# A change to a kernel

A Trainium2 kernel in Tile. Each change is traced through the code before it is run; then its result is given, and at the end why.

## The inputs

The reference program's inputs, by name, type and shape:

~~~text
x: float32 [32, 112, 256]
ctx_1024: float32 [32, 375, 256]
L0_attn_W_qkv: float32 [256, 768]
L0_attn_W_out: float32 [256, 256]
L0_xattn_Wq: float32 [256, 256]
L0_xattn_Wkv: float32 [256, 512]
L0_xattn_Wo: float32 [256, 256]
L0_xattn_rel_bias: float32 [32, 16]
L0_ffn_router_w: float32 [8, 256]
L0_ffn_gate_w: float32 [8, 256, 512]
L0_ffn_gate_b: float32 [8, 512]
L0_ffn_up_w: float32 [8, 256, 512]
L0_ffn_up_b: float32 [8, 512]
L0_ffn_down_w: float32 [8, 512, 256]
L0_ffn_down_b: float32 [8, 256]
~~~

## The kernel

This version passes the check below. Parts that the changes do not touch are left out, as marked.

~~~python
from contextlib import ExitStack
from functools import partial
import numpy as np
import concourse.bass as bass
import concourse.tile as tile
from concourse import mybir
from concourse.masks import make_identity
from concourse._compat import with_exitstack
F32 = mybir.dt.float32
I32 = mybir.dt.int32
AF = mybir.ActivationFunctionType
ALU = mybir.AluOpType
AX = mybir.AxisListType
PSUM = bass.MemoryType.PSUM
DRAM = bass.MemoryType.DRAM
B, S, D = 32, 112, 256
H, DH = 16, 16
K = 375
WINDOW = 64
NBUCKET = 32
E, FF = 8, 512
P = 128
GB = 4
NG = B // GB
GT = GB * S
KC = 125
NKC = K // KC
NC2 = D // P
NFC = FF // P
NREL = S + K - 1
MASKED = -1.0e30
FAR = 3.0e38
EPS = 1e-5
NX = 5
NWARM = 24
LAG = 4
CAP = B * S
EARLY = 6
NFIRST = 10
NPAIR = 14
NHALF = 15
NTAIL = 3
NT = NPAIR + NHALF
NB = 2 * NPAIR + NHALF
TOK = B * S
ROW = D + 1 + E
NONE = E * CAP
IN_ORDER = {mybir.EngineType.PE, mybir.EngineType.DVE, mybir.EngineType.Activation}
FILLS = 28
WROW = NC2 * FF * 2 + NFC * D + 2 * NFC
def _bucket(rel):
    n = abs(rel)
    starts = (12, 16, 23, 32, 46, 64, 91)
    b = n if n < 8 else 8 + sum(n >= s for s in starts)
    return b + (16 if rel > 0 else 0)
def _one_hot_buckets():
    t = np.zeros((NBUCKET, NREL), np.float32)
    for j in range(NREL):
        t[_bucket(K - 1 - j), j] = 1.0
    return t
def _head_parity():
    odd = (np.arange(P) // DH) % 2
    return np.stack([1 - odd, odd], 1).astype(np.float32)
# ... lines 64 to 81 left out
):
    nc = tc.nc
    const = ctx.enter_context(tc.tile_pool(name="const", bufs=1))
    resid = ctx.enter_context(tc.tile_pool(name="resid", bufs=1))
    slots = ctx.enter_context(tc.tile_pool(name="slots", bufs=1, space=DRAM))
    xs = {}
    taken = resid.tile([P, E], F32, name="taken")
    xslots = slots.tile([NONE + 1, ROW], F32, name="xslots")
    def load_x(g):
        xs[g] = resid.tile([S, GB, D], F32, tag="x", name=f"x{g}", bufs=NX)
        nc.sync.dma_start(xs[g], x[g * GB:(g + 1) * GB].rearrange("b s d -> s b d"))
    load_x(0)
    ident = const.tile([P, P], F32, name="ident")
    make_identity(nc, ident)
    par = const.tile([P, 2], F32, name="par")
    nc.sync.dma_start(par, parity)
    loose = {}
    def pool_order():
        traced = nc.cur_bb.bb.instructions
        mark, before_these, these, group = traced[-1], [], [], None
        def queue():
            nonlocal mark, before_these, these, group
            k = len(traced)
            while traced[k - 1] is not mark:
                k -= 1
            mark = traced[-1]
            for ins in traced[k:]:
                if ins.engine != mybir.EngineType.Pool:
                    continue
                own = loose.get(ins.name)
                if own is None or own != group:
                    before_these, these, group = these or before_these, [], own
                these.append(ins)
                for other in before_these:
                    tc.add_manual_dep(
# ... lines 117 to 119 left out
                        ),
                        reason="order",
                    )
        return queue
    keep = ctx.enter_context(tc.tile_pool(name="keep", bufs=1))
    small = ctx.enter_context(tc.tile_pool(name="small", bufs=3))
    dram = ctx.enter_context(tc.tile_pool(name="dram", bufs=1, space=DRAM))
    ps_sc = ctx.enter_context(tc.tile_pool(name="ps_sc", bufs=4, space=PSUM))
    ps_tr = ctx.enter_context(tc.tile_pool(name="ps_tr", bufs=2, space=PSUM))
    ps_pj = ctx.enter_context(tc.tile_pool(name="ps_pj", bufs=2, space=PSUM))
    def whole(name, shape, pattern, base=0, channel=0):
        i = keep.tile(shape, I32, tag="whole", name=f"{name}_i")
        nc.gpsimd.iota(i, pattern=pattern, base=base, channel_multiplier=channel)
        f = keep.tile(shape, F32, name=name)
        nc.gpsimd.tensor_copy(f, i)
        return f
    def over(v, shape, axis):
        return v.unsqueeze(axis).to_broadcast(shape)
    def row_of(ap):
        return bass.IndirectOffsetOnAxis(ap=ap, axis=0)
    with ExitStack() as att, ExitStack() as own_att:
        wpool = att.enter_context(tc.tile_pool(name="wpool", bufs=1))
        one = att.enter_context(tc.tile_pool(name="one", bufs=1))
        two = att.enter_context(tc.tile_pool(name="two", bufs=2))
        selfp = own_att.enter_context(tc.tile_pool(name="selfp", bufs=1, side="right"))
        def weight(name, ap, n, pool=wpool):
            t = pool.tile([P, NC2, n], F32, tag=name, name=name)
            nc.sync.dma_start(t, ap.rearrange("(c p) n -> p c n", p=P))
            return t
        w_qkv_sb = weight("w_qkv_sb", w_qkv, 3 * D, selfp)
        w_out_sb = weight("w_out_sb", w_out, D, selfp)
        hot = two.tile([NBUCKET, NREL], F32, tag="ct", name="hot")
        nc.sync.dma_start(hot, one_hot)
        rb = wpool.tile([NBUCKET, H], F32, name="rb")
# ... lines 154 to 157 left out
        rw_sb = keep.tile([P, NC2, 32], F32, name="rw_sb")
        db_sb = keep.tile([64, D], F32, name="db_sb")
        gates_sb = keep.tile([S, 2, 2, 32], F32, name="gates_sb")
# ... lines 161 to 167 left out
        neghalf = keep.tile([S, GB], F32, name="neghalf")
        nc.gpsimd.memset(neghalf, -0.5)
        normed = {}
        def first_norm():
            xg = xs[0]
            st = small.tile([S, GB, nc.vector.BN_STATS_DIM], F32, tag="st", name="st_first")
            mv = small.tile([S, GB, nc.vector.BN_AGGR_DIM], F32, tag="mv", name="mv_first")
            rstd = small.tile([S, GB], F32, tag="rstd", name="rstd_first")
            shift = small.tile([S, GB], F32, tag="shift", name="shift_first")
            xn = selfp.tile([S, GB, D], F32, tag="xn", name="xn_first")
# ... lines 178 to 201 left out
        warm = ps_pj.tile([P, P], F32, tag="pj", name="warm")
# ... lines 203 to 205 left out
        wmask = selfp.tile([S, S], F32, name="wmask")
# ... lines 207 to 215 left out
        before = keep.tile([S, E, E], F32, name="before")
# ... lines 217 to 221 left out
        earlier = keep.tile([S, S], F32, name="earlier")
# ... lines 223 to 227 left out
        ones = keep.tile([S, P], F32, name="ones")
# ... lines 229 to 231 left out
        zeros = wpool.tile([P, ROW], F32, name="zeros")
# ... lines 233 to 237 left out
        bias = wpool.tile([S, H, K], F32, name="bias")
        def spread_bias():
            vps = ps_pj.tile([P, 512], F32, tag="pj", name="vps")
            nc.tensor.matmul(vps[:H, :NREL], rb, hot, start=True, stop=True)
            by_rel = two.tile([H, NREL], F32, tag="ct", name="by_rel")
            nc.vector.tensor_copy(by_rel, vps[:H, :NREL])
            by_rel_d = dram.tile([H, NREL], F32, name="by_rel_d")
# ... lines 245 to 253 left out
        def follow(ins, others, reason):
            for other in others:
                tc.add_manual_dep(
                    ins, other.name,
                    mybir.DependencyInfo(mybir.DependencyClass.Sync, mybir.DependencyReason.DATA),
                    reason=reason,
                )
        def padded(name, rows, n, pool=wpool):
            t = pool.tile([rows, n, H, 2 * DH], F32, name=name)
            nc.gpsimd.memset(t, 0.0)
            nc.gpsimd.memset(t[:, :, :, DH:DH + 1], 1.0)
            return t
        v_self = padded("v_self", S, GB, selfp)
        outs = [one.tile([P, 2, 2, NC2, P], F32, name=f"outs{i}") for i in range(2)]
# ... lines 268 to 271 left out
        def norm(g, n, b2):
            xg = xs[g]
            if b2 == 0:
                normed[g, n] = (
                    small.tile([S, GB, nc.vector.BN_STATS_DIM], F32, tag="st", name=f"st{g}_{n}"),
                    small.tile([S, GB, nc.vector.BN_AGGR_DIM], F32, tag="mv", name=f"mv{g}_{n}"),
# ... lines 278 to 284 left out
            rstd = small.tile([S, GB], F32, tag="rstd", name=f"rstd{g}_{n}")
            shift = small.tile([S, GB], F32, tag="shift", name=f"shift{g}_{n}")
# ... lines 287 to 291 left out
        def scale(g, n, b2):
            if b2 == 0:
                tag, width = ("xr", ROW) if n == 3 else ("xn", D)
                pool = keep if n == 3 else selfp
                xn = pool.tile([S, GB, width], F32, tag=tag, name=f"xn{g}_{n}")
                normed[g, n] = xn, *normed[g, n]
# ... lines 298 to 305 left out
        def norm_t(g, n, c):
            if c == 0:
                normed[g, n].append(keep.tile([P, NC2, GT], F32, tag="xnT", name=f"xnT{g}_{n}"))
            xn, xnT = normed[g, n]
            tp = ps_pj.tile([P, GB, S], F32, tag="pj", name=f"tp{g}_{n}_{c}")
            for b in range(GB):
                nc.tensor.transpose(tp[:, b, :], xn[:, b, c * P:(c + 1) * P], ident[:S, :S])
            nc.scalar.copy(xnT[:, c, :], tp.rearrange("p b s -> p (b s)"))
        def project(ps, w, xT):
            for k in range(NC2):
                nc.tensor.matmul(ps, w[:, k, :], xT[:, k, :], start=(k == 0), stop=(k == NC2 - 1))
        def by_parity(dst, ps, at_once=False):
            nc.scalar.mul(dst[:, 0, :], ps, par[:, 0:1])
            if at_once:
                nc.vector.tensor_scalar(dst[:, 1, :], ps, par[:, 1:2], None, op0=ALU.mult)
            else:
                nc.scalar.mul(dst[:, 1, :], ps, par[:, 1:2])
        def self_q(g, c):
            q = selfp.tile([P, GT], F32, tag=f"q_self{c}", name=f"q_self{g}_{c}")
            ps = ps_pj.tile([P, GT], F32, tag="pj", name=f"qps{g}_{c}")
            project(ps, w_qkv_sb[:, :, c * P:(c + 1) * P], normed[g, 1][1])
            nc.scalar.mul(q, ps, DH ** -0.5)
            self_in[g, c] = [q]
        def self_k(g, c):
            k = selfp.tile([P, 2, GT], F32, tag=f"k_self{c}", name=f"k_self{g}_{c}")
            ps = ps_pj.tile([P, GT], F32, tag="pj", name=f"kps{g}_{c}")
            project(ps, w_qkv_sb[:, :, D + c * P:D + (c + 1) * P], normed[g, 1][1])
            by_parity(k, ps, g == 0)
            self_in[g, c].append(k)
        def heads(v):
            return v.rearrange("q (h d) -> q h d", d=DH)
        def self_v(g, b2):
            xnT = normed[g, 1][1]
            ps = ps_pj.tile([S, 2, D], F32, tag="pj", name=f"vps{g}_{b2}")
# ... lines 340 to 350 left out
        def cross_queries(g, c):
            if c == 0:
                cross_q[g] = two.tile([P, NC2, 2, GT], F32, tag="q_cross", name=f"q_cross{g}")
            ps = ps_pj.tile([P, GT], F32, tag="pj", name=f"q2ps{g}_{c}")
            project(ps, wq_sb[:, :, c * P:(c + 1) * P], normed[g, 2][1])
            by_parity(cross_q[g][:, c], ps, g == 0)
        def load_context(g, b):
            ct = two.tile([P, NC2, K], F32, tag="ct", name=f"ct{g}_{b}")
            nc.sync.dma_start(ct, ctx_t[g * GB + b].rearrange("(c p) k -> p c k", p=P))
            keys[g, b] = [ct]
        def cross_k(g, b, c):
            if c == 0:
                keys[g, b].append(two.tile([P, NC2, K], F32, tag="kT", name=f"kT{g}_{b}"))
            ct, kT = keys[g, b]
            ps = ps_pj.tile([P, K], F32, tag="pj", name=f"k2ps{g}_{b}_{c}")
            project(ps, wkv_sb[:, :, c * P:(c + 1) * P], ct)
            nc.scalar.copy(kT[:, c, :], ps)
        def cross_v(g, b, js):
            ct = keys[g, b][0]
            ps = ps_pj.tile([KC, len(js), D], F32, tag="pj", name=f"v2ps{g}_{b}_{js[0]}")
# ... lines 371 to 380 left out
        def scores(cross, selfs):
            name = "_".join(str(v) for part in (cross or (), *selfs) for v in part)
            w = two.tile([S, 4, K + S], F32, tag="w", name=f"w{name}", bufs=3)
            low = small.tile([S, 3, 4], F32, tag="low", name=f"low{name}")
            at = K if cross else 0
            sc = [ps_sc.tile([S, 512], F32, tag="sc", name=f"sc{name}_{r}") for r in range(4)]
            if cross:
# ... lines 388 to 396 left out
            if selfs:
                g, b, s = selfs[0]
                c, p = divmod(s, 2)
                n, at_b = len(selfs), slice(b * S, (b + 1) * S)
                q, k = self_in[g, c]
                for r in range(4):
                    rows = slice(32 * r, 32 * r + 32)
                    nc.tensor.matmul(
                        sc[r][:, at:at + n * S].rearrange("q (p k) -> q p k", p=n),
                        q[rows, at_b], k[rows, p:p + n, at_b], start=True, stop=True,
                    )
            spans = []
            if cross:
                spans.append((0, K))
            spans += [(at + i * S, at + (i + 1) * S) for i in range(len(selfs))]
            for r in range(4):
                for i, (lo, hi) in enumerate(spans):
                    if cross and i == 0:
                        c, p = divmod(cross[2], 2)
                        add = bias[:, 8 * c + 2 * r + p, :]
                    else:
                        add = wmask
                    nc.vector.tensor_tensor_reduce(
# ... lines 420 to 429 left out
        def weigh(cross, selfs, j, w):
            n = NKC if cross else 0
            if j == 0:
                name = "_".join(str(v) for part in (cross or (), *selfs) for v in part)
                wT = two.tile([KC, NKC + 1, 4, S], F32, tag="wT", name=f"wT{name}", bufs=3)
                if cross:
                    turned["c", *cross] = wT, 0
                for i, part in enumerate(selfs):
                    turned["s", *part] = wT, n + i
            wT, _ = turned[("c", *cross) if cross else ("s", *selfs[0])]
            lo, m = (j * KC, KC) if j < n else (n * KC + (j - n) * S, S)
            kind = "c" if j < n else "s"
            tp = ps_tr.tile([KC, 4, S], F32, tag="tr", name=f"{kind}tr{wT.name}_{j}")
            for r in range(4):
                nc.tensor.transpose(tp[:m, r, :], w[:, r, lo:lo + m], ident[:S, :S])
            nc.scalar.activation(wT[:m, j], tp[:m], AF.Exp, scale=-1.0)
        def average(half, cross, own):
            sides = [("c", cross)] * bool(cross) + [("s", own)] * bool(own)
            av = ps_pj.tile(
                [P, len(sides), 2, S], F32, tag="pj",
                name="av" + "_".join(f"{k}{g}_{b}_{half}" for k, (g, b) in sides),
            )
            if half == 0:
                avs[cross, own] = outs.pop(0)
                outs.append(avs[cross, own])
            for i, (k, (g, b)) in enumerate(sides):
                for p in range(2):
                    wT, first = turned.pop((k, g, b, 2 * half + p))
                    n = NKC if k == "c" else 1
                    for j in range(n):
                        for r in range(4):
                            h = 8 * half + 2 * r + p
                            if k == "c":
                                v, x = v_cross[b % 2][:, j, h, :], wT[:, j, r, :]
                            else:
                                v, x = v_self[:, b, h, :], wT[:S, first, r, :]
                            nc.tensor.matmul(
                                av[32 * r:32 * r + 32, i, p, :], v, x,
                                start=(j == 0), stop=(j == n - 1),
                            )
            nc.scalar.copy(avs[cross, own][:, :len(sides), :, half, :S], av)
        queries = {}
        def divide(cross, own):
            out_t, n = avs[cross, own], bool(cross) + bool(own)
            by_q = one.tile([P, 2, 2, 8, 2 * DH], F32, tag="by_q", name=f"by_q{len(queries)}")
            flat = by_q[:, :n].rearrange("q i p m d -> q (i p m) d")
# ... lines 476 to 479 left out
            tot = small.tile([P, 32], F32, tag="tot_av", name=f"tot_av{len(queries)}")
# ... lines 481 to 484 left out
            )
            queries[cross, own] = by_q
        def turn(cross, own):
            out_t, by_q, n = avs[cross, own], queries[cross, own], bool(cross) + bool(own)
            for i in range(n):
                nc.vector.transpose(
                    out_t[:, i, 0].rearrange("q c k -> q (c k)"),
                    by_q[:, i, :, :, 0:DH].rearrange("q p m d -> q m p d"),
                )
        def attended(cross, own):
            oT = avs.pop((cross, own))
            sides = [(cross, wo_sb)] * bool(cross) + [(own, w_out_sb)] * bool(own)
            name = "_".join(f"{g}_{b}" for (g, b), _ in sides)
            ps = ps_pj.tile([S, len(sides), D], F32, tag="pj", name=f"ops{name}")
# ... lines 499 to 509 left out
        def logits(g):
            xnT = normed[g, 3][1]
            ps = ps_pj.tile([P, S], F32, tag="pj", name=f"lgps{g}")
            for k in range(NC2):
                for b in range(GB):
                    nc.tensor.matmul(
                        ps[32 * b:32 * b + 32, :], rw_sb[:, k, :], xnT[:, k, b * S:(b + 1) * S],
                        start=(k == 0), stop=(k == NC2 - 1),
                    )
            lT = small.tile([P, S], F32, tag="lT", name=f"lT{g}", bufs=1)
            nc.scalar.copy(lT, ps)
            probs[g] = lT
        def choose(g):
            ps = ps_pj.tile([S, GB, 32], F32, tag="pj", name=f"lg{g}")
            nc.tensor.transpose(ps.rearrange("s b e -> s (b e)"), probs[g], ident)
            lg = ps[:, :, :E]
            top = small.tile([S, GB], F32, tag="top", name=f"top{g}")
            pr = small.tile([S, GB, E], F32, tag="pr", name=f"pr{g}")
            nc.vector.tensor_reduce(top, lg, AX.X, ALU.max)
            nc.vector.tensor_tensor(
                pr, lg, top.unsqueeze(2).to_broadcast([S, GB, E]), op=ALU.subtract
            )
            nc.scalar.activation(pr, pr, AF.Exp)
            probs[g] = [pr]
        def rank(g):
            pr = probs[g][0]
            tot = small.tile([S, GB], F32, tag="tot", name=f"tot{g}")
# ... lines 537 to 540 left out
            )
            mine = pr.unsqueeze(3).to_broadcast(four)
            other = pr.unsqueeze(2).to_broadcast(four)
            gt = small.tile(four, F32, tag="gt", name=f"gt{g}", bufs=1)
            eq = small.tile(four, F32, tag="eq", name=f"eq{g}", bufs=1)
            nc.vector.tensor_tensor(gt, other, mine, op=ALU.is_gt)
            nc.vector.tensor_tensor(eq, other, mine, op=ALU.is_equal)
            probs[g] += [gt, eq]
        def front(g):
            pr, gt, eq = probs[g]
            nc.gpsimd.tensor_tensor(
                eq, eq, before.unsqueeze(1).to_broadcast(four), op=ALU.mult
            )
            nc.gpsimd.tensor_tensor(gt, gt, eq, op=ALU.add)
        def gate(g):
            pr, gt, _ = probs.pop(g)
            rank = small.tile([S, GB, E], F32, tag="rank", name=f"rank{g}")
            nc.vector.tensor_reduce(rank, gt, AX.X, ALU.add)
            picks = small.tile([S, 2, GB, E], F32, tag="picks", name=f"picks{g}")
            nc.gpsimd.tensor_scalar(picks[:, 0], rank, 0.5, None, op0=ALU.is_lt)
            nc.gpsimd.tensor_scalar(picks[:, 1], rank, 1.5, None, op0=ALU.is_lt)
            nc.gpsimd.tensor_tensor(pr, pr, picks[:, 1], op=ALU.mult)
            picked[g] = picks
            gates_of[g] = pr
        def weight_gates(g):
            pr = gates_of[g]
            tot2 = small.tile([S, GB], F32, tag="tot", name=f"tot2{g}")
# ... lines 568 to 582 left out
        def count(g):
            count = ps_pj.tile([P, 2, GB * E], F32, tag="pj", name=f"count{g}")
# ... lines 585 to 587 left out
            row = small.tile([S, GB, E], F32, tag="row", name=f"row{g}")
# ... lines 589 to 595 left out
        def address(g):
            row, picks = rows_of[g], picked.pop(g)
            part = small.tile([S, 2, GB, E], F32, tag="part", name=f"part{g}")
            at = small.tile([S, 2, GB], F32, tag="at", name=f"at{g}")
            for k in range(2):
                nc.gpsimd.tensor_tensor(part[:, k], row, picks[:, k], op=ALU.mult)
            nc.gpsimd.tensor_tensor(part[:, 1], part[:, 1], part[:, 0], op=ALU.subtract)
            nc.vector.tensor_reduce(at, part, AX.X, ALU.add)
            to = small.tile([S, 2, GB], I32, tag="to", name=f"to{g}")
            nc.vector.tensor_copy(to, at)
            rows_of[g] = to
        def send(g, b):
            to, xn = rows_of[g], normed[g, 3][0]
            for k in range(2):
                sent = nc.gpsimd.indirect_dma_start(
                    out=xslots, out_offset=bass.IndirectOffsetOnAxis(
                        ap=to[:, k, b:b + 1], axis=0),
                    in_=xn[:, b, :], in_offset=None,
                )
                tc.declare_no_dep(sent.ins, group="sent", reason="rows differ")
                tc.add_to_no_dep_group("sent", sent.ins)
                all_sent.append(sent.ins)
                loose[sent.ins.name] = "sent"
        def blank(i, after):
            n = NONE // FILLS
            part = xslots[i * n:(i + 1) * n, :].rearrange("(p n) d -> p n d", p=P)
            filled = nc.sync.dma_start(part, zeros.unsqueeze(1).to_broadcast([P, n // P, ROW]))
            follow(filled.ins, [scored[after]], "not sooner")
        turned_gates = {}
        def turn_gates(g):
            tp = ps_pj.tile([64, 2, S], F32, tag="pj", name=f"gtp{g}")
            for i in range(2):
                nc.tensor.transpose(
                    tp[:, i, :], gates_sb[:, i].rearrange("s b e -> s (b e)"), ident[:S, :S]
                )
            gT = small.tile([64, 2, S], F32, tag="gT", name=f"gT{g}", bufs=1)
            nc.scalar.copy(gT, tp)
            turned_gates[g] = gT
        def down_bias(g):
            gT = turned_gates.pop(g)
            ps = [ps_pj.tile([S, 2, D], F32, tag="pj", name=f"dbps{g}_{b2}") for b2 in range(2)]
# ... lines 637 to 642 left out
            for b2 in range(2):
                half = xs[g][:, 2 * b2:2 * b2 + 2, :]
                nc.vector.tensor_tensor(half, half, ps[b2], op=ALU.add)
            mine = out[g * GT:(g + 1) * GT, :].rearrange("(b s) d -> s b d", s=S)
            nc.sync.dma_start(mine, xs[g])
        pairs, singles = slice(0, 2 * NPAIR), slice(2 * NPAIR, NB)
        edges = whole("edges", [P, E, CAP // P], [[0, E], [P, CAP // P]])
        evens = whole("evens", [P, E, CAP // P // 2], [[0, E], [2, CAP // P // 2]], base=2)
        region = whole("region", [P, E], [[CAP, E]])
        lane = whole("lane", [P, 1], [[0, 1]], channel=1)
        index = [whole("index_p", [P, NPAIR], [[1, NPAIR]])]
        index.append(whole("index_h", [P, NHALF], [[1, NHALF]]))
        slot_at = keep.tile([P, NB], F32, name="slot_at")
        beyond = keep.tile([P, NB], F32, name="beyond")
        for at_blocks, n, m in ((pairs, NPAIR, 2), (singles, NHALF, 1)):
            for t, step, base in ((slot_at, m * P, 0), (beyond, 0, TOK)):
                i = keep.tile([P, n, m], I32, tag="whole", name=f"of{m}_{base}_i")
# ... lines 660 to 665 left out
        upto = keep.tile([P, E, E], F32, name="upto")
# ... lines 667 to 672 left out
        in_tail = keep.tile([1, 1], I32, name="in_tail")
        def tmp(name, shape, tag=None, **kw):
            return keep.tile(shape, F32, tag=tag or name, name=f"{name}{len(plans)}", **kw)
        def marks(v, edges_, op, name):
            n = edges_.shape[-1]
            fills = tmp(f"fills_{name}", [P, E, n], "large")
            out_ = tmp(name, [P, E], bufs=2)
            nc.vector.tensor_tensor(fills, over(v, [P, E, n], 2), edges_, op=op)
            nc.vector.tensor_reduce(out_, fills, AX.X, ALU.add)
            return out_
        def lay_out(which, npair, nhalf, start, have, pairs_of, blocks_of):
            kinds = [(0, npair, slice(0, npair), 2)]
            if nhalf:
                kinds.append((1, nhalf, slice(npair, npair + nhalf), 1))
            nt = npair + nhalf
            ends, begins = tmp("ends", [P, 2, E]), tmp("begins", [P, 2, E])
            paired, left = tmp("paired", [P, E], bufs=2), tmp("left", [P, E])
            def in_order(k, counts):
                sums = tmp("sums", [P, E, E])
                nc.vector.tensor_tensor(sums, over(counts, [P, E, E], 1), upto, op=ALU.mult)
                nc.vector.tensor_reduce(ends[:, k], sums, AX.X, ALU.add)
                nc.vector.tensor_tensor(begins[:, k], ends[:, k], counts, op=ALU.subtract)
# ... lines 695 to 701 left out
            if nhalf:
                nc.vector.scalar_tensor_tensor(
                    left, paired, -2.0, blocks_of, op0=ALU.mult, op1=ALU.add
                )
                in_order(1, left)
                nc.vector.tensor_scalar(
                    in_tail, ends[0:1, 1, E - 1:E], float(NTAIL - NHALF), 0.0,
                    op0=ALU.add, op1=ALU.max,
                )
# ... lines 711 to 715 left out
                yield
            own, past = tmp("own", [P, nt, E], bufs=2), tmp("past", [P, nt, E], "large")
            values = {"shift": tmp("shift_by", [P, 2, E]), "rest": tmp("rest_by", [P, 2, E])}
            for k, n, tiles_at, m in kinds:
# ... lines 720 to 724 left out
                nc.vector.tensor_tensor(
                    own[:, tiles_at], i, over(begins[:, k], by, 1), op=ALU.is_ge
                )
                nc.vector.tensor_tensor(
                    values["shift"][:, k], start, behind[:, k], op=ALU.subtract
                )
                nc.vector.tensor_tensor(values["rest"][:, k], have, behind[:, k], op=ALU.add)
            nc.vector.tensor_tensor(own, own, past, op=ALU.subtract)
            yield
            expert = tmp("expert", [P, nt])
            nc.vector.tensor_reduce(expert, past, AX.X, ALU.add)
            weigh_i = keep.tile([P, nt], I32, tag="weigh", name=f"weigh{which}", bufs=2)
            nc.vector.tensor_scalar(
                expert, expert, float(E - 1), float(P), op0=ALU.min, op1=ALU.mult
            )
            nc.vector.tensor_scalar(weigh_i, expert, lane[:, 0:1], None, op0=ALU.add)
            of_tile = {}
            for name in ("shift", "rest"):
                part = tmp(f"part_of_{name}", [P, nt, E], "large")
                for k, n, tiles_at, m in kinds:
                    nc.vector.tensor_tensor(
                        part[:, tiles_at], own[:, tiles_at],
                        over(values[name][:, k], [P, n, E], 1), op=ALU.mult,
                    )
                of_tile[name] = tmp(f"{name}_of", [P, nt])
                nc.vector.tensor_reduce(of_tile[name], part, AX.X, ALU.add)
            yield
            nb = 2 * npair + nhalf
            there, rows = tmp("there", [P, nb]), tmp("rows", [P, nb])
            for out_, op, v in ((there, ALU.is_lt, "rest"), (rows, ALU.add, "shift")):
                for k, n, tiles_at, m in kinds:
                    at = slice(k * 2 * npair, k * 2 * npair + n * m)
                    of = slice(k * 2 * NPAIR, k * 2 * NPAIR + n * m)
                    nc.vector.tensor_tensor(
                        out_[:, at].rearrange("p (i h) -> p i h", h=m),
                        slot_at[:, of].rearrange("p (i h) -> p i h", h=m),
                        over(of_tile[v][:, tiles_at], [P, n, m], 2), op=op,
                    )
            nc.vector.scalar_tensor_tensor(
                rows, rows, float(-NONE), there, op0=ALU.add, op1=ALU.mult
            )
            rows_i = keep.tile([P, nb], I32, tag="rows_i", name=f"rows_i{which}", bufs=2)
            nc.vector.tensor_scalar(rows_i, rows, float(NONE), None, op0=ALU.add)
            aside = tmp("aside", [P, nb], bufs=2)
            nc.vector.tensor_scalar(aside, there, -1.0, 1.0, op0=ALU.mult, op1=ALU.add)
            for k, n, tiles_at, m in kinds:
                at = slice(k * 2 * npair, k * 2 * npair + n * m)
                of = slice(k * 2 * NPAIR, k * 2 * NPAIR + n * m)
                nc.vector.tensor_tensor(aside[:, at], aside[:, at], beyond[:, of], op=ALU.mult)
            plans[which] = weigh_i, rows_i, aside, own, paired
        def first_plan():
            have = tmp("have", [P, E], bufs=2)
            nc.vector.tensor_tensor(have, taken, region, op=ALU.subtract)
            full = marks(have, edges[:, :, 2::2], ALU.is_ge, "pairs_of")
            yield
            yield from lay_out(0, NFIRST, 0, region, have, full, None)
        def later_plan():
            done = plans[0][4]
            start, have = tmp("start", [P, E]), tmp("have", [P, E], bufs=2)
            nc.vector.scalar_tensor_tensor(
                start, done, float(2 * P), region, op0=ALU.mult, op1=ALU.add
            )
            nc.vector.tensor_tensor(have, taken, start, op=ALU.subtract)
            blocks_of = marks(have, edges, ALU.is_gt, "blocks_of")
            pairs_of = marks(blocks_of, evens, ALU.is_ge, "pairs_of")
            yield
            yield from lay_out(1, NPAIR, NHALF, start, have, pairs_of, blocks_of)
        order = [(0, i, 2 * i, 2) for i in range(NFIRST)]
        halves = 0
        for i in range(NPAIR):
            order.append((1, i, 2 * i, 2))
            while halves * NPAIR < (i + 1) * (NHALF - NTAIL):
                order.append((1, NPAIR + halves, 2 * NPAIR + halves, 1))
                halves += 1
        body = len(order)
        for i in range(NPAIR + NHALF - NTAIL, NT):
            order.append((1, i, 2 * NPAIR + i - NPAIR, 1))
        pool_of, fetched = {}, {}
        def fetch_weights(k):
            which, i, first, n = order[k]
            weigh_i = plans[which][0]
            early = k < 2
            w = pool_of["early" if early else "wts"].tile(
                [P, WROW], F32, tag="w", name=f"w{k}", bufs=2 if early else 5
            )
            nc.gpsimd.indirect_dma_start(
                out=w, out_offset=None, in_=expert_w, in_offset=row_of(weigh_i[:, i:i + 1])
            )
            fetched[k] = [w]
        def fetch_rows(k):
            which, i, first, n = order[k]
            rows_i = plans[which][1]
            early = k < 2
            xg = pool_of["early" if early else "work"].tile(
                [P, 2, ROW], F32, tag="xg", name=f"xg{k}", bufs=2 if early else 5
            )
            for h in range(n):
                got = nc.gpsimd.indirect_dma_start(
                    out=xg[:, h, :], out_offset=None, in_=xslots,
                    in_offset=row_of(rows_i[:, first + h:first + h + 1]),
                )
                follow(got.ins, all_sent[:2 * B * EARLY // NG] if which == 0 else all_sent, "rows")
            fetched[k].append(xg)
        def fetch(k):
            fetch_weights(k)
            fetch_rows(k)
        def target(k):
            which, i, first, n = order[k]
            aside, own = plans[which][2:4]
            xg, work = fetched[k][1], pool_of["work"]
            to = work.tile([P, 2], I32, tag="to", name=f"to{k}")
            gates = work.tile([P, 2, E], F32, tag="gates", name=f"gates{k}")
            gate = work.tile([P, 2], F32, tag="gate", name=f"gate{k}")
            nc.vector.tensor_tensor(
                to[:, :n], xg[:, :n, D], aside[:, first:first + n], op=ALU.add
            )
            nc.vector.tensor_tensor(
                gates[:, :n], xg[:, :n, D + 1:], over(own[:, i], [P, n, E], 1), op=ALU.mult
            )
            nc.vector.tensor_reduce(gate[:, :n], gates[:, :n], AX.X, ALU.add)
            return to, gate
        def tiles_of(k):
            return pool_of["work" if k else "early"]
        def once(k, n=1):
            return {} if k else {"bufs": n}
        def hidden_of(k):
            return tiles_of(k).tile([P, NFC, 2 * P], F32, tag="hid", name=f"hid{k}", **once(k))
        def turned_in(k):
            n, xg = order[k][3], fetched[k][1]
            tp = ps_tr.tile([P, NC2, 2 * P], F32, tag="tr", name=f"xtp{k}")
            for c in range(NC2):
                for h in range(n):
                    nc.tensor.transpose(
                        tp[:, c, h * P:(h + 1) * P], xg[:, h, c * P:(c + 1) * P], ident
                    )
            xT = tiles_of(k).tile([P, NC2, 2 * P], F32, tag="xT", name=f"xT{k}", **once(k))
            nc.vector.tensor_copy(xT[:, :, :n * P], tp[:, :, :n * P])
            return xT
        def hidden(k, xT, hid, f):
            st, w = order[k][3] * P, fetched[k][0]
            bias_at = 2 * NC2 * FF + NFC * D
            ps = ps_sc.tile([P, 2, 2 * P], F32, tag="sc", name=f"gu{k}_{f}")
            for m in range(2):
                for c in range(NC2):
                    lo = (m * NC2 + c) * FF + f * P
                    nc.tensor.matmul(
                        ps[:, m, :st], w[:, lo:lo + P], xT[:, c, :st],
                        start=(c == 0), stop=(c == NC2 - 1),
                    )
            sil = tiles_of(k).tile([P, 2 * P], F32, tag="sil", name=f"sil{k}_{f}", **once(k, 2))
            nc.scalar.activation(
                sil[:, :st], ps[:, 0, :st], AF.Silu, bias=w[:, bias_at + f:bias_at + f + 1]
            )
            nc.vector.scalar_tensor_tensor(
                hid[:, f, :st], ps[:, 1, :st], w[:, bias_at + NFC + f:bias_at + NFC + f + 1],
                sil[:, :st], op0=ALU.add, op1=ALU.mult,
            )
        def down(k, hid, to, gate):
            n, w = order[k][3], fetched.pop(k)[0]
            py = ps_pj.tile([P, 2, D], F32, tag="pj", name=f"py{k}")
            for h in range(n):
                for f in range(NFC):
                    lo = 2 * NC2 * FF + f * D
                    nc.tensor.matmul(
                        py[:, h, :], hid[:, f, h * P:(h + 1) * P], w[:, lo:lo + D],
                        start=(f == 0), stop=(f == NFC - 1),
                    )
            y = pool_of["work"].tile([P, 2, D], F32, tag="y", name=f"y{k}")
            for h in range(n):
                nc.scalar.mul(y[:, h, :], py[:, h, :], gate[:, h:h + 1])
                added = nc.gpsimd.indirect_dma_start(
                    out=out, out_offset=row_of(to[:, h:h + 1]), in_=y[:, h, :], in_offset=None,
                    compute_op=ALU.add,
                )
                loose[added.ins.name] = k
                if h == 1:
                    tc.declare_no_dep(added.ins, last.ins, reason="tokens of one expert differ")
                last = added
        begun = []
        def begin():
            begun.extend((turned_in(0), hidden_of(0)))
        def go_on(f):
            hidden(0, *begun, f)
        def experts():
            fetch(2)
            pending = None
            for k in range(body):
                if k + 3 < body:
                    fetch(k + 3)
                if k:
                    hid = hidden_of(k)
                    for f in range(NFC):
                        hidden(k, xT, hid, f)
                        if f == 1:
                            yield
                else:
                    hid = begun[1]
                    yield
                to, gate = target(k)
                yield
                if k + 1 < body:
                    xT = turned_in(k + 1)
                if pending is not None:
                    down(*pending)
                pending = (k, hid, to, gate)
                if k == body - 2:
                    down(*pending)
                    pending = None
            down(*pending)
        def tail():
            n = nc.values_load(
                in_tail[0:1, 0:1], min_val=0, max_val=NTAIL,
                skip_runtime_bounds_check_because="at most so many are left",
            )
            for case in tc.Switch(n, NTAIL + 1):
                mine = range(body, body + case)
                for k in mine:
                    fetch(k)
                for k in mine:
                    xT, hid = turned_in(k), hidden_of(k)
                    for f in range(NFC):
                        hidden(k, xT, hid, f)
                    down(k, hid, *target(k))
        steps, averages, items = {}, {}, {}
        def put(slot, fn, *args):
            steps.setdefault(slot, []).append(partial(fn, *args))
        late = {}
        def put_late(slot, fn, *args):
            late.setdefault(slot, []).append(partial(fn, *args))
        def put_norm(norm_at, norm_t_at, g, n, scale_at=None):
            for c in range(NC2):
                put_late(norm_at - 2 + c, norm, g, n, c)
                put(scale_at or norm_at + 1, scale, g, n, c)
                put(norm_t_at, norm_t, g, n, c)
        def put_self_inputs(g, norm_at, norm_t_at, at, v_at, scale_at=None):
            put_norm(norm_at, norm_t_at, g, 1, scale_at)
            for c in range(NC2):
                put(at[c], self_q, g, c)
                put(at[c], self_k, g, c)
                put(v_at[c], self_v, g, c)
        def put_queries(g, norm_at, norm_t_at, q_at):
            put_norm(norm_at, norm_t_at, g, 2)
            for c in range(NC2):
                put(q_at + c, cross_queries, g, c)
        def put_route(g, norm_at, norm_t_at):
            put_norm(norm_at, norm_t_at, g, 3)
            put(norm_t_at + 1, logits, g)
            for i, fn in enumerate((choose, rank, front, gate, weight_gates, count, address)):
                put_late(norm_t_at + 1 + i, fn, g)
            for b in range(GB):
                put(norm_t_at + 8 + b, send, g, b)
            put(norm_t_at + 7, turn_gates, g)
            put(norm_t_at + 9, down_bias, g)
        lead = 20
        slot_of = {}
        def place(slot, kind, *parts):
            cross, selfs = items.get(slot, (None, []))
            if kind == "c":
                cross = parts[0]
            else:
                selfs = list(parts)
            items[slot] = cross, selfs
            for part in parts:
                slot_of[kind, *part] = slot
        base = {g: lead + g * 4 * GB for g in range(NG + 1)}
        for b in range(GB):
            for c in range(NC2):
                for g, first in ((0, 0), (1, 9)):
                    place(first + 2 * b + c, "s", (g, b, 2 * c), (g, b, 2 * c + 1))
            for s in range(4):
                for g in range(NG):
                    place(base[g] + 4 * b + s, "c", (g, b, s))
                for g in range(2, NG):
                    place(base[g - 2] + LAG + 4 * b + s, "s", (g, b, s))
        for half in range(2):
            for kind in "cs":
                for g in range(NG):
                    for b in range(GB):
                        slot = slot_of[kind, g, b, 2 * half + 1] + 3
                        averages.setdefault((slot, half), {})[kind] = g, b
        for (slot, half), sides in averages.items():
            if half == 1:
# ... lines 1007 to 1014 left out
        for i, gb in enumerate(batches):
            prior = [slot_of["c", *batches[i - 1], s] for s in range(4)] if i else [15, 16, 17, 18]
            put(slot_of["c", *batches[i - 2], 1] if i > 1 else 0, load_context, *gb)
            put(prior[1], cross_k, *gb, 0)
            put(prior[2], cross_k, *gb, 1)
# ... lines 1020 to 1030 left out
        for g in range(NG):
# ... lines 1032 to 1035 left out
            if g + 2 < NG:
                put_self_inputs(
                    g + 2, base[g] - 2 if g else 9, base[g] + 1, (base[g] + 2, base[g] + LAG),
                    (base[g] + 6, base[g] + 7), base[g] - 1,
                )
# ... lines 1041 to 1050 left out
        steps[base[NG] + 3].insert(0, partial(go_on, 1))
        put(base[NG] + 3, go_on, 2)
        put_late(base[NG] + 4, go_on, 3)
        made = {}
        with tc.manual_schedule(engines=IN_ORDER):
            queue_pool = pool_order()
            def do(part):
                part()
                queue_pool()
            planning, tiles = iter(()), iter(())
            for slot in range(min(steps), max(steps) + 1):
                if slot == free_self:
                    own_att.close()
                    pool_of["early"] = ctx.enter_context(
                        tc.tile_pool(name="early", side="right", reuse_waits="tile")
                    )
                if slot == free_all:
                    att.close()
                    for name, bufs in (("wts", 5), ("work", 3)):
                        pool_of[name] = ctx.enter_context(
                            tc.tile_pool(name=name, bufs=bufs, reuse_waits="tile")
                        )
                    tiles = experts()
                if slot in plan_at:
                    planning = plan_at[slot]()
                if slot in items:
                    made[slot] = scores(*items[slot])
                parts = []
                if slot - 2 in items:
                    cross, selfs = items[slot - 2]
                    w = made.pop(slot - 2)
                    n = NKC * bool(cross) + len(selfs)
                    parts = [partial(weigh, cross, selfs, j, w) for j in range(n)]
                queue_pool()
                for half in range(2):
                    if sides := averages.get((slot, half)):
                        do(partial(average, half, sides.get("c"), sides.get("s")))
                for part in parts[:2]:
                    do(part)
                rest = parts[2:]
                for fn in steps.get(slot, []):
                    do(fn)
                    if rest:
                        do(rest.pop(0))
                for part in rest:
                    do(part)
                for fn in late.get(slot, []):
                    do(fn)
                next(planning, None)
                next(tiles, None)
                queue_pool()
            for _ in planning:
                next(tiles, None)
                queue_pool()
            for _ in tiles:
                queue_pool()
            queue_pool()
        tail()
def kernel(**inputs):
    import concourse.bacc as _bacc
    from concourse.bass_utils import run_bass_kernel_spmd as _run
    a = {k: np.asarray(v) for k, v in inputs.items()}
    def rows(w):
        n = w.shape[-1]
        return w.reshape(E, -1, P, n).transpose(0, 2, 1, 3).reshape(E * P, -1)
    expert_w = np.concatenate([
        rows(a["L0_ffn_gate_w"]), rows(a["L0_ffn_up_w"]), rows(a["L0_ffn_down_w"]),
        rows(a["L0_ffn_gate_b"][..., None]), rows(a["L0_ffn_up_b"][..., None]),
    ], 1)
    feeds = [
        ("x", a["x"]),
        ("ctx_t", a["ctx_1024"][:, ::-1, :].transpose(0, 2, 1)),
        ("w_qkv", a["L0_attn_W_qkv"]),
        ("w_out", a["L0_attn_W_out"]),
        ("wq", a["L0_xattn_Wq"]),
        ("wkv", a["L0_xattn_Wkv"]),
        ("wo", a["L0_xattn_Wo"]),
        ("rel_bias", a["L0_xattn_rel_bias"]),
        ("router_t", a["L0_ffn_router_w"].T),
        ("expert_w", expert_w),
        ("down_b", a["L0_ffn_down_b"]),
        ("one_hot", _one_hot_buckets()),
        ("parity", _head_parity()),
    ]
    nc = _bacc.Bacc("TRN2", target_bir_lowering=False, num_devices=1)
    arrays, args = {}, []
    for name, v in feeds:
        v = np.ascontiguousarray(v)
        arrays[f"in_{name}_dram"] = v
        args.append(
            nc.dram_tensor(
                f"in_{name}_dram", v.shape, mybir.dt.from_np(v.dtype), kind="ExternalInput"
            ).ap()
        )
    args.append(nc.dram_tensor("out_0_dram", (TOK + 2 * P, D), F32, kind="ExternalOutput").ap())
    with tile.TileContext(nc) as tc:
        decoder_kernel(tc, *args)
    r = _run(nc, [arrays], core_ids=[0])
    return r.results[0]["out_0_dram"][:TOK].reshape(B, S, D)
~~~

## The check

Each version is built for the chip and then run in the instruction-level simulator with its race detector on. The run must end, and the outputs must be finite and agree with the reference within bounds. A version can fail by a data race, a semaphore race, a deadlock, NaN or inf, wrong values, a read of memory that it has not written, or a refusal by the build. The simulator fills memory that was never written with NaN and refuses most reads of bytes that still belong to an earlier tile. Tile gives a tile its slot at its first write; tiles of one tag take their slots in the order in which the code first writes them, while other ready work may be reordered; a deadlock over slots is found when the kernel is built.

## Change 1, to the kernel above

~~~diff
--- before.py
+++ after.py
@@ -792,11 +792,13 @@
         order = [(0, i, 2 * i, 2) for i in range(NFIRST)]
         halves = 0
         for i in range(NPAIR):
-            order.append((1, i, 2 * i, 2))
+            if i < NPAIR - 1:
+                order.append((1, i, 2 * i, 2))
             while halves * NPAIR < (i + 1) * (NHALF - NTAIL):
                 order.append((1, NPAIR + halves, 2 * NPAIR + halves, 1))
                 halves += 1
         body = len(order)
+        order.append((1, NPAIR - 1, 2 * NPAIR - 2, 2))
         for i in range(NPAIR + NHALF - NTAIL, NT):
             order.append((1, i, 2 * NPAIR + i - NPAIR, 1))
         pool_of, fetched = {}, {}
@@ -905,11 +907,12 @@
             begun.extend((turned_in(0), hidden_of(0)))
         def go_on(f):
             hidden(0, *begun, f)
+        left_over = {}
         def experts():
             fetch(2)
             pending = None
             for k in range(body):
-                if k + 3 < body:
+                if k + 3 <= body:
                     fetch(k + 3)
                 if k:
                     hid = hidden_of(k)
@@ -922,22 +925,19 @@
                     yield
                 to, gate = target(k)
                 yield
-                if k + 1 < body:
-                    xT = turned_in(k + 1)
+                xT = turned_in(k + 1)
                 if pending is not None:
                     down(*pending)
                 pending = (k, hid, to, gate)
-                if k == body - 2:
-                    down(*pending)
-                    pending = None
-            down(*pending)
+                if k == body - NTAIL:
+                    left_over["n"] = nc.values_load(
+                        in_tail[0:1, 0:1], min_val=0, max_val=NTAIL,
+                        skip_runtime_bounds_check_because="at most so many are left",
+                    )
+            left_over["end"] = xT, hidden_of(body), target(body), pending
         def tail():
-            n = nc.values_load(
-                in_tail[0:1, 0:1], min_val=0, max_val=NTAIL,
-                skip_runtime_bounds_check_because="at most so many are left",
-            )
-            for case in tc.Switch(n, NTAIL + 1):
-                mine = range(body, body + case)
+            with tc.If(left_over["n"] > 0, preferred_fallthrough_block=False):
+                mine = range(body + 1, len(order))
                 for k in mine:
                     fetch(k)
                 for k in mine:
@@ -945,6 +945,13 @@
                     for f in range(NFC):
                         hidden(k, xT, hid, f)
                     down(k, hid, *target(k))
+        def end():
+            xT, hid, at, pending = left_over["end"]
+            for f in range(NFC):
+                hidden(body, xT, hid, f)
+                if f == 0:
+                    down(*pending)
+            down(body, hid, *at)
         steps, averages, items = {}, {}, {}
         def put(slot, fn, *args):
             steps.setdefault(slot, []).append(partial(fn, *args))
@@ -1106,6 +1113,8 @@
                 queue_pool()
             queue_pool()
         tail()
+        with tc.manual_schedule(engines=IN_ORDER):
+            end()
 def kernel(**inputs):
     import concourse.bacc as _bacc
     from concourse.bass_utils import run_bass_kernel_spmd as _run
~~~

### Trace

1. The hunks, in order.
 - `order`/`body`: the last pair moves outside `body`; the indices into `plans`, `rows_i` and `order` follow.
 - `experts`: the fetch bound becomes `k + 3 <= body`, `turned_in(k + 1)` is unconditional, and the early and final `down` go. A `values_load` of `in_tail` is added at `k == body - NTAIL`. `left_over["end"]` holds xT, hid, to/gate and the pending block.
 - `tail`: the Switch over n becomes one If that runs every tail block; it uses tags w, xg, xT, hid, sil, to, gates, gate, y and PSUM tags tr, sc, pj.
 - `end`: new; it computes block `body` and the pending `down`.
 - Call site: `end()` runs after `tail()` in a second `manual_schedule`.

2. Numbers for `order`. Ten first entries come first. The loop `while halves * NPAIR < (i + 1) * (NHALF - NTAIL)` gives: i=0, 0<12, one half; i=11, bound 144, 140<144, halves=11; i=12, bound 156, 154<156, halves=12; i=13, bound 168, 168<168 is false. Ten plus 13 pairs plus 12 halves makes body=35. `order[35]` is `(1, 13, 26, 2)`, and 36..38 are i=26..28 with first 40..42; NB is 43. The old list had the pair at 35 as well, since no half followed it. The sequence is therefore identical and only `body` fell from 36 to 35.

3. Is every block computed exactly once? k=0: `fetch(2)`, `fetch(3)`, then `turned_in(1)`, with no pending. k=17: `fetch(20)`, `turned_in(18)`, `down(16)`. k=32: `fetch(35)`. k=33 and 34 fetch nothing. k=34: `hidden(34)`, `target(34)`, `turned_in(35)`, `down(33)`, pending=34. Then `target(35)`. `end` does `hidden(35, f)` for f=0..3, `down(34)` after f=0, and `down(35)`. `fetched.pop(34)` and `pop(35)` happen there, after their last other uses. Blocks 36..38 belong to the If, so none is lost or doubled.

4. Is `in_tail` written before the moved load? The write is `nc.vector.tensor_scalar(in_tail, ...)` in the `if nhalf:` branch of `lay_out`, run for `which=1`. `fetch(10)`, traced at k=7, reads `plans[1]`, which `lay_out` sets on its last printed line. Thus the write is traced long before k=32, and the load depends on it through the tile. The lower end of the range 0..3 comes from `max` with 0.0. The load's Pool instruction falls into `queue_pool` with `loose.get` giving None, so it is one more ordered Pool item and forms no cycle. `left_over["n"]` is set before the generator ends; `for _ in tiles` drains it before `tail()`.

5. Weight slots. Tag w has five buffers in `wts`. In the If three weights are fetched before any compute: w36, w37 and w38. Still live are w34 and w35, whose `down` is in `end`, after the If. Does that deadlock? Five slots hold w34..w38, and the ones being replaced are w31, w32, w33, whose last readers are `down(31)`, `down(32)` and `down(33)`; the last is traced at k=34. All precede the If. It fits with nothing spare.

6. Input rows. xg also has five buffers. xg34 and xg35 have their last reads in `turned_in` and `target` before the If; xg31..33 were done earlier. The three new fetches get slots.

7. Tag `hid`, three buffers. `hidden_of(35)` is called before the If but first written in `end`, so its slot comes in the order hid34, hid36, hid37, hid38, hid35. hid34 is held until `down(34)` in `end`. hid36 and hid37 take the other two, hid38 takes hid36's after `down(36)`, and hid35 follows hid37, whose reader `down(37)` is in the If. No first write waits on something later than itself.

8. Tags `to` and `gate`, three buffers each. Blocks 34 and 35 are written before the If and read only in `end`, so one slot is left for three tail blocks. Does `target(37)` wait for ever? `down(36, hid, *target(36))` completes its reads, including the indirect add's use of `to36`, before `target(37)` in code order. Those reads need only PE, ACT, DVE and Pool work on block 36, none of which follows `target(37)`. It serialises, without a cycle.

9. Tags xT, sil, y. xT35 is held across the If; xT36..38 share the other two slots, each released after its own `hidden`. sil and y hold nothing across it, because `down(34)` writes y34 only in `end`.

10. PSUM. py34 and py35 are first written in `end` after `py38`; pj has two buffers and each is read by `nc.scalar.mul` at once. gu tiles use four sc buffers, each drained by Silu and the vector op. xtp35 was copied out before the If. In `end` the PE order is hidden f=0, `down(34)`, f=1..3, `down(35)`. `hid34` is complete by then, so PE never needs a later vector result. Each `start=True` group closes before the next in its tile: in `gu` m=0 finishes before m=1, and in `py` h=0 before h=1. The Trainium skill says a new first matmul clears bits only, not data, so the finished half stays.

11. Running all three tail blocks when n is 1. For an unused block no owner is marked, so `rest` is 0, `there` is 0, `rows_i` becomes NONE, and `aside` becomes `beyond`. `expert` is clamped by `float(E - 1)`, so the weight index is legal. The gate is a sum over `own`, zero there. The add goes to rows from TOK up, and `out` has TOK + 2 * P rows. Unused lanes of body blocks use the same index arithmetic. What row NONE holds rests on left-out lines 233 to 237 and cannot be checked.

12. The accumulating adds to `out`. The Trainium skill warns that an accumulate beside another access of the same bytes loses one unless the earlier completion is awaited. `declare_no_dep(added.ins, last.ins)` covers only h=1 against h=0 of one block, whose tokens are distinct. Adds of 36..38, then 34, then 35 keep tracked dependencies through `out`, on the taken path and on the path that skips the If. Sums may be reordered, which is harmless within fp32 bounds.

13. `end` calls no `queue_pool`, so Pool order there comes only from dependencies. Its few adds are ordered by `out`, and there are no fetches to jam behind them. The new work after an If is the real novelty: slots used inside may or may not have been used, and the waits must hold on both paths. That is generated synchronisation, and no printed line defeats it. `preferred_fallthrough_block` is a builder argument whose handling is not visible.

14. Weighing. No certain fault emerges. The riskiest new access is w38 taking a slot while w34 and w35 stay live across the If; `down(33)` at k=34 closes it. The residual doubt is synchronisation across the skipped block and the builder argument. The forecast is that the version passes.

Verdict before the run: it passes the check (chance of passing: 80 in 100).

### Result

The version deadlocked.

~~~text
DeadlockException: Deadlock detected!
Tile xT36_14618 (needed by I-14590, BassTileConditionalBlock from kernel.py::939) is waiting for a slot of tag 'xT' of pool 'work' (bufs=3); only 1 of that tag's slots is held (by xT35_14562), but this control-flow block can't start until as many are free as its body uses.
If the tiles on a line above must be live at the same time, raise bufs= for their tag or give some of them another tag.
  line 1155, in kernel: with tile.TileContext(nc) as tc:
~~~

## Trying a fix

The message says that the If at line 939 needs slots of tag `xT` in pool `work` (`bufs=3`) for `xT36`, while `xT35` holds one. The block starts only when as many are free as its body uses: three, for blocks 36 to 38. `turned_in(35)` writes `xT35` before the If, and its readers, `hidden(body, ...)`, moved to `end`. So the If waits for `xT35` and `xT35` for code after the If. The same slip hits `hid` (`hid34` plus three of 3) and `to` and `gate` (34 and 35 plus three of 3); `w` fits exactly, 2 + 3 of 5. The repair must keep held tiles out of the body's slots. `early` has idle `xT` and `hid` slots after block 0; `to` and `gate` are tiny and can take five buffers.

~~~diff
--- before.py
+++ after.py
@@ -835,7 +835,7 @@
             aside, own = plans[which][2:4]
             xg, work = fetched[k][1], pool_of["work"]
-            to = work.tile([P, 2], I32, tag="to", name=f"to{k}")
+            to = work.tile([P, 2], I32, tag="to", name=f"to{k}", bufs=5)
             gates = work.tile([P, 2, E], F32, tag="gates", name=f"gates{k}")
-            gate = work.tile([P, 2], F32, tag="gate", name=f"gate{k}")
+            gate = work.tile([P, 2], F32, tag="gate", name=f"gate{k}", bufs=5)
             nc.vector.tensor_tensor(
                 to[:, :n], xg[:, :n, D], aside[:, first:first + n], op=ALU.add
@@ -846,10 +846,12 @@
             nc.vector.tensor_reduce(gate[:, :n], gates[:, :n], AX.X, ALU.add)
             return to, gate
-        def tiles_of(k):
-            return pool_of["work" if k else "early"]
-        def once(k, n=1):
-            return {} if k else {"bufs": n}
+        def tiles_of(k, kept=0):
+            return pool_of["early" if k in (0, kept) else "work"]
+        def once(k, n=1, kept=0):
+            return {"bufs": n} if k in (0, kept) else {}
         def hidden_of(k):
-            return tiles_of(k).tile([P, NFC, 2 * P], F32, tag="hid", name=f"hid{k}", **once(k))
+            return tiles_of(k, body - 1).tile(
+                [P, NFC, 2 * P], F32, tag="hid", name=f"hid{k}", **once(k, 1, body - 1)
+            )
         def turned_in(k):
             n, xg = order[k][3], fetched[k][1]
@@ -860,5 +862,7 @@
                         tp[:, c, h * P:(h + 1) * P], xg[:, h, c * P:(c + 1) * P], ident
                     )
-            xT = tiles_of(k).tile([P, NC2, 2 * P], F32, tag="xT", name=f"xT{k}", **once(k))
+            xT = tiles_of(k, body).tile(
+                [P, NC2, 2 * P], F32, tag="xT", name=f"xT{k}", **once(k, 1, body)
+            )
             nc.vector.tensor_copy(xT[:, :, :n * P], tp[:, :, :n * P])
             return xT
~~~

`xT35` and `hid34` leave `work`, so the body's three slots of each tag come free; `to` and `gate` have 2 + 3 of five. `xT0` and `hid0` are long dead, and `hid35` stays in `work`, so it need not wait for `down(34)`. The two small tags add four little slots, with no large growth. The remaining risks are the exact fit of `w` and the waits and accumulating adds after a skipped If, which the deadlock hid. Chance of passing: 82 in 100.

The patched version passed the check.

The run confirms that the patched version, not run on a chip, builds and computes correctly. It cures the fault: the body finds its slots free, and all of the change's order stays. It gives up only a little memory, two more buffers each for `to` and `gate`. No run tested the `hid`, `to` and `gate` hunks apart from `xT`. Tag `w` has no slot to spare, so one more weight held across the If would need a buffer.

## Why change 1 failed

Tile schedules an If as one discrete unit, so the slots for its body must be free before it starts, whatever reuse the body itself would allow. A tile whose read stays behind the block, as that of `xT35` in `end()` does here, cannot give its slot up in time. The original `tail()` had the same body in a Switch, but `experts()` had finished every block first, so nothing was held.

On a chip. The build stops while the instructions are being ordered, so no program exists and nothing reaches a chip.

The trace in hindsight. Step 9 went wrong: "xT35 is held across the If; xT36..38 share the other two slots, each released after its own `hidden`." It saw the held tile, then assumed that the If could start with two free slots and rotate them as straight-line code does. Step 7 ("hid38 takes hid36's after `down(36)`") and step 8 ("It serialises, without a cycle") assume the same for their tags. Step 5 counted w, two held plus three against five, and its result stands; the same count for the other tags would have shown the shortage. Step 13 noted the work after the If as the novelty, yet looked only at synchronisation, and not at the slots that the unconditional `turned_in(k + 1)` and the reads in `end()` keep held while the If waits to start. Step 14 put the risk on w38, which fits and is unchanged in the patched version, and its forecast of a pass was wrong. The counts in steps 2 and 3 are right.

To carry over. When a tile is written before a Tile If or Switch and read after it, add the slots held across to the slots of that tag the body uses (one for each of its tiles, up to `bufs`), and compare the sum with `bufs`; reuse within the body does not let it start with fewer, as this message shows. A tag such as sil, with twelve tiles in three slots, passes in the patched version because none of it is held across.
